# A change to a kernel

A Trainium2 kernel in raw Bass. Each change is traced through the code before it is run; then its result is given, and at the end why.

## The inputs

From the reference program:

~~~python
kernel_name = 'mk_gnn_resnorm_d4_gnn_r64_590b6a'
~~~

The reference program's inputs, by name, type and shape:

~~~text
x: float32 [50000, 256]
src: int32 [25000]
dst: int32 [25000]
edge_type_16: int32 [25000]
edge_type_24: int32 [25000]
edge_weight: float32 [25000]
L0_gnn_W: float32 [256, 512]
L0_gnn_gamma: float32 [256]
L0_gnn_beta: float32 [256]
L1_gnn_W1: float32 [16, 64, 4, 4]
L1_gnn_root1: float32 [256, 256]
L1_gnn_bias1: float32 [256]
L1_gnn_W2: float32 [16, 64, 4, 4]
L1_gnn_root2: float32 [256, 256]
L1_gnn_bias2: float32 [256]
L2_gnn_relation_emb: float32 [24, 256]
L2_gnn_fc_w: float32 [256, 512]
L2_gnn_fc_b: float32 [256]
L3_gnn_W1: float32 [256, 256]
L3_gnn_b1: float32 [256]
L3_gnn_W2: float32 [256, 256]
L3_gnn_b2: float32 [256]
~~~

## The kernel

This version passes the check below. Parts that the changes do not touch are left out, as marked.

~~~python
from contextlib import ExitStack
import math
import numpy as np
import concourse.bass as bass
from concourse import mybir
F32 = mybir.dt.float32
BF16 = mybir.dt.bfloat16
F16 = mybir.dt.float16
I32 = mybir.dt.int32
ALU = mybir.AluOpType
ACT = mybir.ActivationFunctionType
AX = mybir.AxisListType
P = 128
N_NODES, D, N_EDGES = 50000, 256, 25000
TILES = -(-N_NODES // P)
ROWS = TILES * P
RING = 8
HOP, OCT = 16, 8
ALL_ROWS = ROWS + HOP * P
PAIRS = RING // 2
EP, EC = P, 196
NO_NODE = TILES * P
MAIN = TILES + 1
# ... lines 24 to 27 left out
ROW = D + 2 * R2
GROUP = 32
CHUNK_RING = 8
CHUNK_SLOTS = 24
CHUNKS = -(-(N_EDGES // P + R1 + 1) // CHUNK_SLOTS) * CHUNK_SLOTS
MESSAGES = CHUNKS * P
EPS = 1e-5
FAR = 1 << 20
DST_BATCHES, DST_IN_TABLES = 26, 18
DST_BEFORE = DST_BATCHES + DST_IN_TABLES
SCATTERS_LATER = EC - DST_BEFORE
EMPTY = 1 << 16
RECORD_ROW = 1024
HOPS_FIXED = -(-TILES // HOP) - 1
# ... lines 42 to 47 stand in the diff
OTHER, NODE, KIND, WEIGHT, MESSAGE = range(5)
FIELDS = 5
LOAD, STORE, LAST = range(3)
class Graph:
    def __init__(self, sb, name, shares):
        self.meta = sb(f"{name}_meta", [P, ITEMS, FIELDS], F32)
        self.keep = sb(f"{name}_keep", [P, ITEMS], F32)
        if shares:
            self.first = sb(f"{name}_first", [P, ITEMS], F32)
            self.share = sb(f"{name}_share", [P, ITEMS], F32)
        self.table = sb(f"{name}_table", [1, 3, ITEMS], I32)
        self.groups = sb(f"{name}_groups", [1, 1], I32)
    def prepare(self, sb, name):
        self.buckets = {k: sb(f"{name}_{k}", [P, TILES + 1], I32 if k.startswith("int") else F32)
                        for k in ("count", "end", "base", "seed", "int", "int2")}
class Relations:
    def __init__(self, sb):
        self.index = sb("rel_index", [P, CHUNKS], I32)
        self.kind = sb("rel_kind", [1, CHUNKS], I32)
class Edges:
    def __init__(self, sb):
        self.records = sb("dst_records", [EP, EC, FIELDS], F32)
        self.places = sb("places", [EP, 2, EC], I32)
class Phase:
    def __init__(self, nc, name):
        self.nc, self.name, self.sems, self.ctx = nc, name, [], ExitStack()
# ... lines 74 to 82 left out
    def sb(self, name, shape, dt):
        return self.ctx.enter_context(self.nc.sbuf_tensor(f"{self.name}_{name}", shape, dt))
    def ps(self, name, shape, dt=F32):
        return self.ctx.enter_context(self.nc.psum_tensor(f"{self.name}_ps_{name}", shape, dt))
# ... lines 87 to 95 left out
class Landing:
    def __init__(self, sb, name, size=CHUNK_SLOTS * D):
        self.rows = sb(f"landing_{name}", [P, size], F32)
# ... lines 99 to 102 left out
def load_groups(eng, graph):
    return eng.value_load(graph.groups[0:1, 0:1], min_val=-(-TILES // RING), max_val=-(-MAX_ITEMS // RING))
def move_tiles(sp, graph, s, tiles, source, result, target, later=(), lead=0):
# ... lines 106 to 111 left out
    def load(stream, row, slot, used=None):
        buffer, origin, loaded, done, _ = stream
# ... lines 114 to 120 left out
    for slot in range(RING):
        sp.sem_inc(s["stored"][slot], 16)
    groups = load_groups(sp, graph)
    for stream in streams:
        for ahead in range(0, stream[4], RING):
# ... lines 126 to 142 left out
    for slot in range(RING):
# ... lines 144 to 148 left out
def gather_rows(pool, graph, s, index, gathered, source, extra=0, field=OTHER, count=N_NODES, between=None, wide=False, clear=False):
# ... lines 150 to 152 left out
        for slot in range(RING):
# ... lines 154 to 160 left out
        both = slice(slot, slot + 2)
# ... lines 162 to 167 left out
    groups = load_hops(pool, graph) * 2 if wide else load_groups(pool, graph)
    for pair in range(fixed * PAIRS):
        if pair >= PAIRS:
            pool.wait_ge(s[s["g_last"]], pair * 2 + 2 - RING)
        for item in (2 * pair, 2 * pair + 1):
# ... lines 173 to 189 left out
def ring_sems(ph, x_done, g_done="g_done", residual=False):
    s = {k: ph.sem(k) for k in ("zeroed", "out_ready", "passed", "index_copied")}
    s["in_x"] = [ph.sem(f"in_x{k}") for k in range(RING)]
    s["in_g"] = [ph.pool_dma_sem(f"in_g{k}") for k in range(PAIRS)]
    s["stored"] = [ph.sem(f"stored{k}") for k in range(RING)]
    if residual:
        s["in_res"] = [ph.sem(f"in_res{k}") for k in range(RING)]
        s["res_done"] = ph.sem("res_done")
    s["name"], s["x_done"], s["g_last"], s["ready_from"] = ph.name, x_done, g_done, 0
    return s
class Chain:
    def __init__(self, eng, sem):
        self.eng, self.sem, self.count = eng, sem, 0
    def step(self, instruction):
        self.count += 1
        instruction.then_inc(self.sem, 1)
        self.eng.wait_ge(self.sem, self.count)
class Scatter:
    LISTS = 20
    def __init__(self, pool, sems, target, place, source):
        self.pool, self.sems, self.target, self.place, self.source, self.sent = pool, sems, target, place, source, 0
# ... lines 211 to 214 left out
        self.pool.indirect_dma_start(self.target, bass.IndirectOffsetOnAxis(ap=self.place[:, column:column + 1], axis=0),
                                     self.source(column), None).then_inc(self.sems[part % 2], 16)
# ... lines 217 to 222 left out
class Constants:
    def __init__(self, sb):
        self.iota16 = sb("iota16", [P, TILES + 1], F16)
        self.iota = sb("iota", [P, TILES + 1], F32)
        self.item_id = sb("item_id", [P, ITEM_CHUNKS], F32)
        self.spare_i = sb("spare_i", [P, ITEM_CHUNKS], I32)
        self.spare = sb("spare", [P, ITEM_CHUNKS], F32)
        self.ones_row = sb("ones_row", [P, TILES + 1], F32)
        self.zero_row = sb("zero_row", [P, TILES + 1], BF16)
        self.ones = sb("ones", [P, P], F32)
        self.ones_b = sb("ones_b", [P, P], BF16)
        self.zeros_b = sb("zeros_b", [P, P], BF16)
        self.ident = sb("ident", [P, P], F32)
        self.ident_b = sb("ident_b", [P, P], BF16)
        self.before = sb("before", [P, P], BF16)
        self.not_before = sb("not_before", [P, P], BF16)
def make_constants(nc, c):
    with Phase(nc, "const") as ph:
        made, numbered, spared = ph.sem("made"), ph.sem("numbered"), ph.sem("spared")
# ... lines 242 to 269 left out
class Tables:
    KEEP = 3
    def __init__(self, ph, junk):
        self.ints = ph.sb("ints", [P, 2, 3, ITEM_CHUNKS], I32)
        self.vals = ph.sb("vals", [P, 2, 4, ITEM_CHUNKS], F32)
        self.tile_id = ph.sb("tile_id", [P, 2, ITEM_CHUNKS], F32)
        self.base, self.end, self.tmp, self.tmp2, self.main, self.tile = (
            ph.sb(k, [P, ITEM_CHUNKS], F32) for k in ("base", "end", "tmp", "tmp2", "main", "tile"))
        self.junk = junk
        self.gi = ph.sb("gi", [P, 2], I32)
    def make(self, dve, c, graphs, chain):
# ... lines 281 to 324 left out
    def turn(self, nc, sp, graphs, item_rows, s_rows, s_table):
# ... lines 326 to 341 left out
def sort_edges(nc, c, arrays, graphs, relations, edges, item_records, item_rows, w, parts, a):
# ... lines 343 to 345 left out
    RELATIONS = R1 + 1
    assert EC % BATCH == 0
    with Phase(nc, "sort") as ph:
# ... lines 349 to 351 left out
        spread = ph.sb("in_relation", [P, RELATIONS * EC], F32)
# ... lines 353 to 391 left out
        s_hot, s_hist, s_start = ph.sem("hot"), ph.sem("hist"), ph.sem("start")
# ... lines 393 to 402 left out
        with nc.Block() as block:
# ... lines 404 to 561 left out
            def _(act):
# ... lines 563 to 570 left out
                def clip(column):
# ... lines 572 to 577 left out
                    act.activation(chunk_hot[:, column % BATCH, :], chunk_far[:, k, :], ACT.Relu,
                                   scale=minus_named[:, column:column + 1], bias=named[:, column:column + 1]).then_inc(s_near, 1)
# ... lines 580 to 586 left out
            def _(pool):
                pads = graphs[0].meta
                pool.memset(pads[:, :, NODE:WEIGHT], -1.0)
                pool.memset(pads[:, :, WEIGHT], 0.0).then_inc(s_empty, 1)
# ... lines 591 to 602 left out
                        records.send(batch * BATCH + q)
                    if batch < DST_BATCHES:
                        by_dst.send(by_dst.sent)
                records.finish()
                by_dst.finish()
                assert by_dst.sent == DST_BEFORE
def pass_wait(eng, s, sem, value):
    eng.wait_ge(sem, value)
    eng.sem_inc(s["passed"], 1)
def one_hot(dve, c, graph, out, item, weight, sem):
# ... lines 613 to 624 stand in the diff
        eng.wait_ge(sem, self.number + 1)
    def wait_items(self, eng, sem):
        eng.wait_ge(sem, self.item + 2)
class WidePair(Pair):
    def __init__(self, group, n):
        super().__init__(group * 2, n)
        self.wide = 2 * n % HOP
        self.wide_lap = group + n // RING
    def each_wide(self):
        return [(self.item + q, self.slot + q, self.wide + q) for q in range(2)]
def keep_busy(pe, c, spare, n):
    for _ in range(n):
        pe.matmul(spare, c.ones_b[:], c.zero_row[:], start=True, stop=True)
def run_pairs(eng, graph, steps):
    groups = load_groups(eng, graph)
    for n in range(-max(ahead for _, ahead in steps), 0):
        for step, ahead in steps:
            if n + ahead >= 0:
                step(Pair(0, n + ahead))
    with eng.Fori(0, groups) as g:
# ... lines 645 to 650 stand in the diff
        for step, ahead in steps:
            if n + ahead >= 0:
                step(WidePair(0, n + ahead))
    with eng.Fori(0, hops) as g:
        for n in range(RING):
            for step, ahead in steps:
                step(WidePair(g, n + ahead))
class Norm:
    def __init__(self, ph, name, eps, slots=RING):
        self.sum, self.minus_mean, self.squares, self.sd, self.scale, self.bias = (
            ph.sb(f"{name}_{k}", [P, slots], F32) for k in ("sum", "minus_mean", "squares", "sd", "scale", "bias"))
        self.junk_slots = 2 if slots == RING else 4
        self.junk = ph.sb(f"{name}_junk", [P, self.junk_slots, D], F32)
        self.centred, self.squared, self.rooted, self.scaled, self.shifted = (
            ph.sem(f"{name}_{k}") for k in ("centred", "squared", "rooted", "scaled", "shifted"))
        self.eps = eps
    def centre(self, dve, pair):
        dve.tensor_scalar(self.minus_mean[:, pair.both], self.sum[:, pair.both], -1.0 / D, None, ALU.mult)\
            .then_inc(self.centred, 1)
    def square(self, act, pair, values):
        pair.wait(act, self.centred)
        for q, (j, k) in enumerate(pair.each()):
            if self.junk_slots == 4 and q >= 4:
                act.wait_ge(self.squared, j - 3)
            act.activation(self.junk[:, k % self.junk_slots, :], values[:, k, :], ACT.Square, bias=self.minus_mean[:, k:k + 1],
                           accum_out=self.squares[:, k:k + 1]).then_inc(self.squared, 1)
    def spread(self, act, pair, values):
        self.square(act, pair, values)
        pair.wait_items(act, self.squared)
        act.activation(self.sd[:, pair.both], self.squares[:, pair.both], ACT.Sqrt, scale=1.0 / D, bias=self.eps[:])\
            .then_inc(self.rooted, 1)
    def invert(self, dve, pair):
        pair.wait(dve, self.rooted)
        dve.reciprocal(self.scale[:, pair.both], self.sd[:, pair.both]).then_inc(self.scaled, 1)
    def shift(self, dve, pair):
        pair.wait(dve, self.scaled)
        dve.tensor_tensor(self.bias[:, pair.both], self.minus_mean[:, pair.both], self.scale[:, pair.both], ALU.mult)\
            .then_inc(self.shifted, 1)
    def apply(self, act, s, pair, result, values, scale=None, done=None):
        pass_wait(act, s, self.shifted, pair.number + 1)
        for _, k in pair.each():
            act.wait_ge(s["stored"][k], (pair.lap + 1) * 16)
            act.activation(result[:, k, 0:D], values[:, k, :], ACT.Identity,
# ... lines 694 to 700 stand in the diff
        spare = unused[:].rearrange("p i f -> p (i f)")
        scaled, shifted = (spare[:, n * RING * D:(n + 1) * RING * D].rearrange("p (k d) -> p k d", d=D) for n in range(2))
        both = ph.sb("both", [P, HOP, 2 * D], F32)
        x, x_t = both[:, :, 0:D], both[:, :, D:2 * D]
        index = ph.sb("index", [P, RING, 1], I32)
        hot = ph.sb("hot", [P, RING, P], F32)
        ps_a = [ph.ps(f"a{k}", [P, 2 * D])[:, 0:D] for k in range(2)]
        ps_b = [ph.ps(f"b{k}", [P, 2 * D])[:, 0:D] for k in range(4)]
        s = ring_sems(ph, "summed", "a_done")
        for k in ("made", "a_done", "acc", "b_done", "products", "scaled", "shifted", "summed", "cleared", "rest_cleared"):
# ... lines 711 to 714 left out
        with nc.Block() as block:
            @block.sync
            def _(sp):
# ... lines 718 to 721 left out
                def load(row, slot):
                    sp.dma_start(both[:, slot, :], x_both[bass.ds(row, P), :]).then_inc(in_both[slot], 16)
# ... lines 724 to 727 left out
                for slot in range(RING):
                    sp.sem_inc(s["stored"][slot], 16)
                hops = load_hops(sp, graph)
                with sp.Fori(0, hops) as g:
                    for half in range(2):
# ... lines 733 to 735 left out
                        for k in range(RING):
                            sp.wait_ge(s["summed"], first + (k + 1))
                            load(next_rows[k], half * RING + k)
                            sp.wait_ge(s["out_ready"], first + (k + 1))
                            sp.dma_start(x_out[bass.ds(rows[k], P), :], result[:, k, :]).then_inc(s["stored"][k], 16)
                for slot in range(RING):
                    sp.wait_ge(s["stored"][slot], (hops * 2 + 1) * 16)
                    sp.sem_inc(s["passed"], 1)
                for slot in range(HOP):
                    sp.wait_ge(in_both[slot], (hops + 1) * 16)
                    sp.sem_inc(s["passed"], 1)
            @block.gpsimd
# ... lines 748 to 754 stand in the diff
                assert by_dst.sent == SCATTERS_LATER
            @block.vector
            def _(dve):
                def make(pair):
                    for j, k in pair.each():
                        one_hot(dve, c, graph, hot[:, k, :], j, graph.meta[:, bass.ds(j, 1), WEIGHT], s["made"])
                def accumulate(pair):
                    for j, k in pair.each():
                        pass_wait(dve, s, s["a_done"], j + 1)
                        dve.wait_ge(s["acc"], j + 1)
                        dve.scalar_tensor_tensor(agg_t[:, k, :], agg_t[:, (k - 1) % RING, :],
                                                 graph.keep[:, bass.ds(j, 1)], ps_a[k % 2], ALU.mult, ALU.add)\
                            .then_inc(s["acc"], 1)
                        one_hot(dve, c, graph, hot[:, (k + 2) % RING, :], j + 2, graph.meta[:, bass.ds(j + 2, 1), WEIGHT],
                                s["made"])
                def centre_inner(pair):
                    pair.wait_items(dve, s["products"])
                    inner.centre(dve, pair)
                def combine(pair):
# ... lines 774 to 776 left out
                    pair.wait(dve, inner.scaled)
# ... lines 778 to 781 left out
                    for j, k, m in pair.each_wide():
                        pass_wait(dve, s, in_both[m], (pair.wide_lap + 1) * 16)
                        dve.wait_ge(s["shifted"], j + 1)
                        dve.scalar_tensor_tensor(summed[:, k, :], shifted[:, k, :], 0.0, x[:, m, :], ALU.max, ALU.add,
                                                 accum_out=outer.sum[:, k:k + 1]).then_inc(s["summed"], 1)
                def centre_outer(pair):
                    pair.wait_items(dve, s["summed"])
                    outer.centre(dve, pair)
                dve.memset(agg_t[:, RING - 1, :], 0.0).then_inc(s["zeroed"], 1)
# ... lines 791 to 794 left out
                dve.sem_inc(s["acc"], 1)
# ... lines 796 to 799 left out
            def _(act):
                def take(pair):
                    for j, k in pair.each():
                        act.wait_ge(s["b_done"], j + 1)
# ... lines 804 to 809 left out
            def _(pe):
                def gather_sum(pair):
# ... lines 812 to 818 left out
                def product(pair):
# ... lines 820 to 830 left out
def count_edges_and_message(nc, c, graphs, all_node_rows, relations, records, name, blocks, x_in, messages, landing):
# ... lines 832 to 839 left out
    graph, node_rows = graphs[1], all_node_rows[1]
    assert FAST % P == 0 and FIRST_LOOK + 2 * FAST_GROUPS <= PAIRS_ALL
    with Phase(nc, name) as ph:
        R = CHUNK_RING
        wide = ph.sb("wide", [P, 2, R1, P], F32)
        gathered, message = landing.slots(CHUNK_SLOTS), ph.sb("message", [P, R, D], F32)
        x_t = ph.sb("x_t", [P, R, D], F32)
# ... lines 847 to 849 left out
        hot = ph.sb("hot", [P, RING, P], BF16)
# ... lines 851 to 858 left out
        ps_x = [ph.ps(f"x{k}", [P, 2, D]) for k in range(2)]
# ... lines 860 to 863 left out
        s = {k: ph.sem(k) for k in ("made", "counted", "taken", "zeroed", "passed", "name_turned", "named", "named_out", "keyed",
                                    "summed", "hot_t", "kind2", "looked", "own", "shared", "chain", "last", "meta",
                                    "compared", "wide", "turned", "xt", "product", "message")}
# ... lines 867 to 870 left out
        with nc.Block() as block:
            @block.sync
            def _(sp):
# ... lines 874 to 895 left out
                groups = load_groups(sp, graph)
# ... lines 897 to 917 left out
            def _(pool):
                limit = pool.alloc_register(f"limit_{name}")
                pool.reg_mov(limit, N_NODES - 1)
                for chunk in range(CHUNKS):
                    slot = chunk % CHUNK_SLOTS
# ... lines 923 to 928 left out
            def _(dve):
# ... lines 930 to 932 left out
                def make(item, half):
                    quad = slice(half * HALF, (half + 1) * HALF)
                    dve.tensor_tensor(hot[:, quad, :], graph.meta[:, bass.ds(item, HALF), NODE].unsqueeze(2).broadcast_to([P, HALF, P]),
                                      c.iota[:, 0:P].unsqueeze(1).broadcast_to([P, HALF, P]), ALU.is_equal)
                    kinds(kind[:, quad, :], item, HALF).then_inc(s["made"], 1)
# ... lines 938 to 973 left out
                groups = load_groups(dve, graph)
                for n in ("own", "hot_t", "kind2"):
                    dve.sem_inc(s[n], FAST_GROUPS)
                dve.sem_inc(s["made"], 2 * FAST_GROUPS)
# ... lines 978 to 1008 left out
            def _(act):
# ... lines 1010 to 1016 left out
                groups = load_groups(act, graph)
# ... lines 1018 to 1027 left out
            def _(pe):
                regs = [pe.alloc_register(f"kind_{name}_{k}") for k in range(R)]
                last_regs = [pe.alloc_register(f"last{k}") for k in range(RING)]
                def turn(pair):
# ... lines 1032 to 1038 left out
                def product(pair, kinds):
# ... lines 1040 to 1078 left out
                groups = load_groups(pe, graph)
# ... lines 1080 to 1099 left out
def message_phase(nc, c, relations, name, blocks, x_in, messages, landing):
    with Phase(nc, name) as ph:
        R = CHUNK_RING
        wide = ph.sb("wide", [P, 2, R1, P], F32)
        gathered, message = landing.slots(CHUNK_SLOTS), ph.sb("message", [P, R, D], F32)
        x_t = ph.sb("x_t", [P, R, D], F32)
        ps_x = [ph.ps(f"x{k}", [P, 2, D]) for k in range(2)]
# ... lines 1107 to 1114 left out
        with nc.Block() as block:
# ... lines 1116 to 1129 left out
            def _(pool):
                limit = pool.alloc_register(f"limit_{name}")
                pool.reg_mov(limit, N_NODES - 1)
                for chunk in range(CHUNKS):
                    slot = chunk % CHUNK_SLOTS
# ... lines 1135 to 1140 left out
            def _(pe):
                regs = [pe.alloc_register(f"kind_{name}_{k}") for k in range(R)]
                def turn(lap, n):
# ... lines 1144 to 1149 left out
                def product(pair, n, kinds):
# ... lines 1151 to 1174 left out
                lap = CHUNKS // CHUNK_SLOTS - 1
# ... lines 1176 to 1182 left out
            def _(act):
                with act.Fori(0, laps) as lap:
                    for n in range(R // 2):
                        act.wait_ge(s_turned, lap * (R // 2) + (n + 1))
                        act.copy(x_t[:, 2 * n:2 * n + 2, :], ps_x[n % 2][:]).then_inc(s_xt, 1)
            @block.vector
            def _(dve):
# ... lines 1190 to 1192 left out
                with dve.Fori(1, laps) as lap:
                    for n in range(R // 2):
                        dve.wait_ge(s_stored[n], lap * 16)
                        dve.sem_inc(s_passed, 1)
                        dve.wait_ge(s_product, lap * (R // 2) + (n + 1))
                        dve.tensor_copy(message[:, 2 * n:2 * n + 2, :], ps_m[n % 2][:]).then_inc(s_message, 1)
def relation_layer(nc, c, graph, name, root, bias, eps, x_in, messages, x_out, landing, residual=None, project=None):
    with Phase(nc, name) as ph:
        gathered = landing.slots(RING)
        x, x_t, total, biased = (
            ph.sb(k, [P, RING, D], F32) for k in ("x", "x_t", "total", "biased"))
        result = ph.sb("result", [P, RING, D if project is None else ROW], F32)
        res, summed = (None, None) if residual is None else (ph.sb(k, [P, RING, D], F32) for k in ("res", "summed"))
        index = ph.sb("index", [P, RING, 1], I32)
        hot = ph.sb("hot", [P, RING, P], F32)
        if project is not None:
            heads = project
            y_t = ph.sb("y_t", [P, 4, D], F32)
            ps_y = [ph.ps(f"y{k}", [P, 2, D]) for k in range(2)]
            ps_p = [ph.ps(f"p{k}", [P, 2 * D])[:, 0:4 * R2].rearrange("p (k r) -> p k r", k=2) for k in range(2)]
        r = 0 if project is None else 2
        ps_x = [ph.ps(f"x{k}", [P, 2, D]) for k in range(2)]
        ps_b = [ph.ps(f"b{k}", [P, 2, D]) for k in range(2)]
        s = ring_sems(ph, "turned", "b_done", residual is not None)
        for k in ("made_hot", "turned", "xt", "b_done", "total", "biased", "summed", "applied", "y_turned", "yt", "projected"):
            s[k] = ph.sem(k)
        if project is not None:
            s["ready_from"] = 4
        norm = Norm(ph, "norm", eps) if residual is not None else None
        both_bias = bias[:].unsqueeze(1).broadcast_to([P, 2, D])
        with nc.Block() as block:
# ... lines 1224 to 1230 stand in the diff
            @block.vector
            def _(dve):
                def make_hot(pair):
                    for j, k in pair.each():
                        one_hot(dve, c, graph, hot[:, k, :], j, graph.share[:, bass.ds(j, 1)], s["made_hot"])
                def add_up(pair, q):
                    j, k = pair.each()[q]
                    if q == 0:
                        pass_wait(dve, s, s["b_done"], pair.item + 2)
                    dve.wait_ge(s["total"], j + 1)
                    dve.scalar_tensor_tensor(total[:, k, :], total[:, (k - 1) % RING, :],
                                             graph.keep[:, bass.ds(j, 1)], ps_b[k // 2 % 2][:, k % 2, :],
                                             ALU.mult, ALU.add).then_inc(s["total"], 1)
                def add_bias(pair):
                    if residual is None:
                        dve.wait_ge(s["total"], pair.item + 3)
                        dve.tensor_tensor(biased[:, pair.both, :], total[:, pair.both, :], both_bias, ALU.add)\
                            .then_inc(s["biased"], 1)
                    else:
                        for j, k in pair.each():
                            pass_wait(dve, s, s["in_res"][k], (pair.lap + 1) * 16)
                        dve.tensor_tensor(biased[:, pair.both, :], res[:, pair.both, :], both_bias, ALU.add)\
                            .then_inc(s["res_done"], 2)
                def add_residual(pair):
                    pass_wait(dve, s, s["res_done"], pair.item + 2)
                    for j, k in pair.each():
                        dve.wait_ge(s["total"], j + 2)
                        dve.scalar_tensor_tensor(summed[:, k, :], total[:, k, :], 1.0, biased[:, k, :], ALU.mult, ALU.add,
                                                 accum_out=norm.sum[:, k:k + 1]).then_inc(s["summed"], 1)
                def centre(pair):
                    pair.wait_items(dve, s["summed"])
                    norm.centre(dve, pair)
                def finish(pair):
                    pair.wait(dve, s["projected"])
                    dve.tensor_copy(result[:, pair.both, D:], ps_p[pair.slot // 2 % 2]).then_inc(s["out_ready"], 2)
# ... lines 1266 to 1270 left out
                if residual is None:
                    steps = [(lambda p: add_up(p, 0), 1), (make_hot, 3), (lambda p: add_up(p, 1), 1), (add_bias, 0)]
                else:
                    steps = [(lambda p: add_up(p, 0), r + 1), (add_bias, r + 2), (lambda p: add_up(p, 1), r + 1), (make_hot, r + 3),
# ... lines 1275 to 1278 left out
            def _(act):
                def evacuate(pair):
                    pair.wait_items(act, s["turned"])
                    for j, k in pair.each():
                        act.activation(x_t[:, k, :], ps_x[k // 2 % 2][:, k % 2, :], ACT.Copy,
                                       scale=graph.first[:, bass.ds(j, 1)]).then_inc(s["xt"], 1)
                def relu(pair):
                    pass_wait(act, s, s["biased"], pair.number + 1)
# ... lines 1287 to 1289 left out
                def evacuate_y(pair):
                    pair.wait(act, s["y_turned"])
                    q = slice(pair.slot % 4, pair.slot % 4 + 2)
                    act.copy(y_t[:, q, :], ps_y[pair.slot // 2 % 2][:]).then_inc(s["yt"], 1)
                if residual is None:
                    run_pairs(act, graph, ((evacuate, 4), (relu, 0)))
                else:
# ... lines 1297 to 1299 left out
                    steps = [(lambda p: norm.spread(act, p, summed), r), (evacuate, r + 4)]
# ... lines 1301 to 1303 left out
            def _(pe):
                def turn(pair):
                    if not isinstance(pair.number, int) or pair.number > 1:
                        pe.wait_ge(s["xt"], pair.item - 2)
                    for j, k in pair.each():
                        pe.wait_ge(s["in_x"][k], (pair.lap + 1) * 16)
# ... lines 1310 to 1312 left out
                        last.then_inc(s["turned"], 1)
                def products(pair):
# ... lines 1315 to 1317 left out
                    for j, k in pair.each():
                        sums = ps_b[k // 2 % 2][:, k % 2, :]
                        pe.wait_ge(s["xt"], j + 1)
                        for f in range(2):
                            pe.matmul(sums, x_t[:, k, f * P:(f + 1) * P], root[:, f, :], start=(f == 0), stop=False)
                        pe.wait_ge(s["in_g"][k // 2], (pair.lap + 1) * 32)
                        pe.matmul(sums, hot[:, k, :], gathered[:, k, :], start=False, stop=True).then_inc(s["b_done"], 1)
                def turn_y(pair):
                    pe.wait_ge(s["yt"], pair.number + 1)
                    pair.wait_items(pe, s["applied"])
                    for j, k in pair.each():
                        for f in range(2):
                            last = pe.transpose(ps_y[k // 2 % 2][:, k % 2, f * P:(f + 1) * P],
                                                result[:, k, f * P:(f + 1) * P], c.ident[:])
                    last.then_inc(s["y_turned"], 1)
                def project_y(pair):
                    pe.wait_ge(s["out_ready"], pair.item + 2)
                    pe.wait_ge(s["yt"], pair.number + 3)
# ... lines 1336 to 1339 left out
                    last.then_inc(s["projected"], 1)
                run_pairs(pe, graph, ((products, r + 2), (turn, r + 4)) + (((turn_y, 1), (project_y, 0)) if project else ()))
def interaction_layer(nc, c, graph, w1, w2, bias, eps, x_in, x_out, landing):
    with Phase(nc, "l3") as ph:
        gathered = landing.slots(RING)
        x, agg_t, x_t, mix_t, biased, leaky, summed, result = (
            ph.sb(k, [P, RING, D], F32) for k in ("x", "agg_t", "x_t", "mix_t", "biased", "leaky", "summed",
                                                  "result"))
        index = ph.sb("index", [P, RING, 1], I32)
        hot = ph.sb("hot", [P, RING, P], F32)
# ... lines 1350 to 1359 stand in the diff
        norm = Norm(ph, "norm", eps)
# ... lines 1361 to 1367 stand in the diff
            @block.vector
            def _(dve):
                def make(pair):
# ... lines 1371 to 1398 stand in the diff
                        .then_inc(s["guarded"], 1)
                def invert(pair):
                    pair.wait(dve, s["guarded"])
                    dve.reciprocal(inverse[:, pair.both], guarded[:, pair.both]).then_inc(s["inverted"], 1)
# ... lines 1403 to 1463 stand in the diff
LN_SCALE = 16
class InverseRoot:
    def __init__(self, ph, name):
        self.v, self.log, self.y, self.a, self.b, self.root = (
            ph.sb(f"{name}_{k}", [P, HOP], F32) for k in ("v", "log", "y", "a", "b", "root"))
        self.have_v, self.logged, self.first, self.s_a, self.s_b, self.done = (
            ph.sem(f"{name}_{k}") for k in ("have_v", "logged", "first", "s_a", "s_b", "done"))
    def guess(self, act, shift, pair):
        pair.wait(act, self.have_v)
        act.activation(self.log[:, pair.both], self.v[:, pair.both], ACT.Ln, scale=float(2 ** LN_SCALE)).then_inc(self.logged, 1)
        pair.wait(act, self.logged)
        act.activation(self.y[:, pair.both], self.log[:, pair.both], ACT.Exp, scale=-0.5, bias=shift[:])\
            .then_inc(self.first, 1)
    def square(self, dve, pair):
        pair.wait(dve, self.first)
        dve.tensor_tensor(self.a[:, pair.both], self.y[:, pair.both], self.y[:, pair.both], ALU.mult).then_inc(self.s_a, 1)
    def weigh(self, dve, pair):
        pair.wait(dve, self.s_a)
        dve.scalar_tensor_tensor(self.b[:, pair.both], self.a[:, pair.both], -0.5, self.v[:, pair.both], ALU.mult, ALU.mult)\
            .then_inc(self.s_b, 1)
    def improve(self, dve, pair):
        pair.wait(dve, self.s_b)
# ... lines 1486 to 1488 left out
class Octet:
    def __init__(self, group, n, general=None):
        self.number = group * 2 + n
        self.item = group * HOP + OCT * n
        self.base = OCT * (n % 2)
        self.half = n % 2
        self.lap = group + n // 2
        self.both = slice(self.base, self.base + OCT)
        self.dynamic = not isinstance(self.number, int)
        self.landing = self.half
        self.landings = self.lap + (1 - HOPS_FIXED + OCTETS_FIXED // LANDINGS)
        self.general = general if self.dynamic else self.number >= OCTETS_FIXED
        assert self.general is not None
        if not self.general and not self.dynamic:
            self.landing, self.landings = self.number % LANDINGS, self.number // LANDINGS + 1
        self.landed_at = slice(self.landing * OCT, (self.landing + 1) * OCT)
# ... lines 1505 to 1508 left out
    def each(self):
        return [(self.item + q, self.base + q) for q in range(OCT)]
    def after(self, n):
        return self.dynamic or self.number >= n
    def wait(self, eng, sem):
        eng.wait_ge(sem, self.number + 1)
    def wait_items(self, eng, sem):
        eng.wait_ge(sem, self.item + OCT)
# ... lines 1517 to 1521 left out
        for step, ahead in steps:
# ... lines 1523 to 1525 left out
        for step, ahead in steps:
# ... lines 1527 to 1533 left out
def attention_hop(nc, c, graph, name, node_rows, w, x_in, x_out, landing, residual=None):
    last_hop = residual is not None
    width = D if last_hop else ROW
    with Phase(nc, name) as ph:
        x = ph.sb("x", [P, HOP, width], F32)
        head = ph.sb("head", [P, HOP, R2], F32)
        gathered = landing.slots(LANDINGS * OCT, ROW)
# ... lines 1541 to 1545 left out
        chance, hot = ph.sb("chance", [P, OCT, P], F32), ph.sb("hot", [P, OCT, P], F32)
        z = ph.sb("z", [P, HOP, width], F32)
        result = ph.sb("result", [P, HOP, width], F32)
        both, own = ph.sb("both", [P, OCT, R2], F32), ph.sb("own", [P, OCT, R2], F32)
# ... lines 1550 to 1555 left out
        res = ph.sb("res", [P, OCT, D], F32) if last_hop else None
        ps_e = ph.ps("e", [P, OCT, P])
        ps_s = ph.ps("s", [P, 2 * D])
        ps_a = ps_s[:, 0:OCT * R2].rearrange("p (k r) -> p k r", r=R2)
# ... lines 1560 to 1567 left out
        def sums(q):
# ... lines 1569 to 1590 left out
        in_x, in_head, in_res = ([[ph.sem(f"{n}_{kind}{k}") for k in range(2)] for kind in ("fixed", "later")]
# ... lines 1592 to 1594 left out
        if last_hop:
            norm, inv2 = Norm(ph, "norm", None, HOP), InverseRoot(ph, "inv2")
        with nc.Block() as block:
# ... lines 1598 to 1736 left out
            def _(dve):
# ... lines 1738 to 1758 left out
                    dve.tensor_tensor(both[:], ps_a, gathered[:, o.landed_at, D:D + R2], ALU.add).then_inc(s["both"], 1)
# ... lines 1760 to 1767 left out
                def guard(o):
# ... lines 1769 to 1835 left out
                def centre(o):
# ... lines 1837 to 1862 left out
                if last_hop:
                    steps = [(add_residual, 0), (find_kinds, 3), (centre, 0), (scores, 2), (guard, 1), (part(add_self, 0), 1),
# ... lines 1865 to 1875 left out
                def measure(o, first, n):
                    for j, k in o.each()[first:first + n]:
                        if o.general:
                            act.wait_ge(s["added"], j + 2)
                        else:
                            act.wait_ge(s["mixed"], j + 1)
                        act.activation(squares[:, k % OCT, :], z[:, k, 0:D], ACT.Square, accum_out=total_sq[:, k:k + 1])\
                            .then_inc(s["squared"], 1)
# ... lines 1884 to 1908 left out
                def apply(o):
                    pass_wait(act, s, norm.shifted, o.number + 1)
                    for j, k in o.each()[SCALED_BY_DVE:]:
                        act.activation(result[:, k, :], result[:, k, :], ACT.Identity, scale=inv2.root[:, k:k + 1],
                                       bias=norm.bias[:, k:k + 1]).then_inc(s["out_ready"], 1)
# ... lines 1914 to 1942 left out
                def spread(o, h):
                    if h == 0:
                        o.wait(pe, s["score"])
                        o.wait(pe, s["masked"])
                    first = o.base + h * 4
                    if o.after(1):
                        pe.wait_ge(s["made"], o.number * 2 + (h - 1))
                    pe.matmul(ps_e[:, h * 4:h * 4 + 4, :], c.ident_b[:], mask[:, first:first + 4, :], start=True, stop=False)
                    for q in range(4):
                        last = pe.matmul(ps_e[:, h * 4 + q, :], score[:, first + q:first + q + 1].broadcast_to([P, P]),
                                         c.ident[:], start=False, stop=(q == 3))
                    if h == 1:
                        last.then_inc(s["e_done"], 1)
# ... lines 1956 to 1983 left out
    def __init__(self, sb):
        self.heads = sb("heads_w", [P, 2, 2 * R2], F32)
        self.heads_bias = sb("heads_bias", [P, OCT, R2], F32)
        self.l3 = [sb(f"l3_w{k}", [P, 2, D], F32) for k in range(2)]
        self.l3_bias = sb("l3_bias", [P, D], F32)
        self.eps = sb("eps", [P, 1], F32)
        self.shift = sb("shift", [P, 1], F32)
# ... lines 1991 to 1994 left out
        self.bias = [sb(f"l1_bias{k}", [P, D], F32) for k in range(2)]
class WeightParts:
    def __init__(self, sb):
        self.fc = sb("fc", [P, 2, 2 * D + 1], F32)
        self.rel = sb("rel", [P, 2, R2], F32)
        self.bias2 = sb("bias2", [P, D], F32)
# ... lines 2001 to 2051 left out
def build(nc, a, out):
    def dram(name, shape, dt=F32):
        return nc.dram_tensor(name, shape, dt).ap()
    with ExitStack() as ctx:
        def sb(name, shape, dt):
            return ctx.enter_context(nc.sbuf_tensor(name, shape, dt))
# ... lines 2058 to 2066 left out
        with ExitStack() as first:
            def sb_first(name, shape, dt):
                return first.enter_context(nc.sbuf_tensor(name, shape, dt))
# ... lines 2070 to 2122 left out
~~~

## The check

Each version is built for the chip and then run in the instruction-level simulator with its race detector on. The run must end, and the outputs must be finite and agree with the reference within bounds. A version can fail by a data race, a semaphore race, a deadlock, NaN or inf, wrong values, a read of memory that it has not written, or a refusal by the build. The simulator fills memory that was never written with NaN and refuses most reads of bytes that still belong to an earlier tile.

## Change 1, to the kernel above

~~~diff
--- before.py
+++ after.py
@@ -42,6 +42,7 @@
 OCTETS_FIXED = HOPS_FIXED * 2
 LATER = -(-MAX_ITEMS // RING) * RING + 3 * RING - OCTETS_FIXED * OCT
 LANDINGS = 3
+PAIRS_FIXED = OCTETS_FIXED * OCT // 2
 assert OCTETS_FIXED % LANDINGS == 0
 assert EMPTY > NO_NODE and MAIN % OCT == 0 and EP * EC - N_EDGES <= P
 assert EP * EC >= N_EDGES and max(R1, R2) < GROUP and ITEMS <= RECORD_ROW
@@ -613,12 +614,14 @@
     dve.tensor_scalar(out, c.iota[:, 0:P], graph.meta[:, bass.ds(item, 1), NODE],
                       weight, ALU.is_equal, ALU.mult).then_inc(sem, 1)
 class Pair:
-    def __init__(self, group, n):
+    def __init__(self, group, n, general=None):
         self.number = group * PAIRS + n
         self.item = group * RING + 2 * n
         self.slot = 2 * n % RING
         self.lap = group + n // PAIRS
         self.both = slice(self.slot, self.slot + 2)
+        self.bank = self.slot // 2 % 2
+        self.general = general if general is not None else isinstance(self.number, int) and self.number >= PAIRS_FIXED
     def each(self):
         return [(self.item + q, self.slot + q) for q in range(2)]
     def wait(self, eng, sem):
@@ -645,6 +648,25 @@
         for n in range(PAIRS):
             for step, ahead in steps:
                 step(Pair(g, n + ahead))
+def run_split_pairs(eng, graph, steps):
+    most = max(ahead for _, ahead in steps)
+    looped = (PAIRS_FIXED - most) // PAIRS
+    groups = load_groups(eng, graph)
+    for n in range(-most, 0):
+        for step, ahead in steps:
+            if n + ahead >= 0:
+                step(Pair(0, n + ahead))
+    with eng.Fori(0, looped) as g:
+        for n in range(PAIRS):
+            for step, ahead in steps:
+                step(Pair(g, n + ahead, general=False))
+    for n in range(looped * PAIRS, PAIRS_FIXED):
+        for step, ahead in steps:
+            step(Pair(0, n + ahead))
+    with eng.Fori(PAIRS_FIXED // PAIRS, groups) as g:
+        for n in range(PAIRS):
+            for step, ahead in steps:
+                step(Pair(g, n + ahead, general=True))
 def run_wide_pairs(eng, graph, steps):
     hops = load_hops(eng, graph)
     for n in range(-max(ahead for _, ahead in steps), 0):
@@ -694,7 +716,7 @@
                            scale=(self.scale if scale is None else scale)[:, k:k + 1], bias=self.bias[:, k:k + 1])\
                 .then_inc(s["out_ready"] if done is None else done, 1)
 def mean_layer(nc, c, graph, w, gamma, beta, eps, x_in, x_both, x_out, edges, records, landing, unused):
-    PAIRS_FIXED = TILES // RING * PAIRS
+    PAIRS_UNROLLED = TILES // RING * PAIRS
     with Phase(nc, "l0") as ph:
         gathered = landing.slots(RING)
         agg_t, products, summed, result = (ph.sb(k, [P, RING, D], F32) for k in ("agg_t", "products", "summed", "result"))
@@ -748,7 +770,7 @@
             def _(pool):
                 by_dst = Scatter(pool, s_records, records[:], edges.places[:, 1, :], lambda column: edges.records[:, column, :])
                 def between(pair):
-                    for n in range(pair * SCATTERS_LATER // PAIRS_FIXED, (pair + 1) * SCATTERS_LATER // PAIRS_FIXED):
+                    for n in range(pair * SCATTERS_LATER // PAIRS_UNROLLED, (pair + 1) * SCATTERS_LATER // PAIRS_UNROLLED):
                         by_dst.send(DST_BEFORE + n)
                 gather_rows(pool, graph, s, index, gathered, x_in, extra=2, between=between, wide=True, clear=True)
                 by_dst.finish()
@@ -1224,7 +1246,7 @@
             @block.sync
             def _(sp):
                 later = () if residual is None else ((res, residual, s["in_res"], s["res_done"], 4 + 2 * r),)
-                move_tiles(sp, graph, s, x, x_in, result, x_out, later, lead=4 + 2 * r)
+                move_tiles(sp, graph, s, x, x_in, result, x_out, later, lead=4 + 2 * r if later else 6)
             @block.gpsimd
             def _(pool):
                 gather_rows(pool, graph, s, index, gathered, messages, field=MESSAGE, count=MESSAGES)
@@ -1350,10 +1372,10 @@
         squares = ph.sb("squares", [P, 2, D], F32)
         square_sum, length, guarded, inverse = (ph.sb(k, [P, RING], F32) for k in ("square_sum", "length", "guarded",
                                                                                    "inverse"))
-        ps_a = [ph.ps(f"a{k}", [P, 2 * D])[:, 0:D] for k in range(2)]
-        ps_x = [ph.ps(f"x{k}", [P, 2 * D])[:, 0:D] for k in range(2)]
-        ps_b = [ph.ps(f"b{k}", [P, 2 * D])[:, 0:D] for k in range(4)]
-        s = ring_sems(ph, "summed", "a_done")
+        res = ph.sb("res", [P, RING, D], F32)
+        ps_a, ps_x, ps_b = ([ph.ps(f"{n}{k}", [P, 2, D]) for k in range(2)] for n in "axb")
+        both_bias = bias[:].unsqueeze(1).broadcast_to([P, 2, D])
+        s = ring_sems(ph, "turned", "a_done", residual=True)
         for k in ("made", "turned", "a_done", "acc", "xt", "mix", "b_done", "biased", "leaky", "squared", "rooted",
                   "guarded", "inverted", "summed"):
             s[k] = ph.sem(k)
@@ -1361,7 +1383,7 @@
         with nc.Block() as block:
             @block.sync
             def _(sp):
-                move_tiles(sp, graph, s, x, x_in, result, x_out, lead=2)
+                move_tiles(sp, graph, s, x, x_in, result, x_out, ((res, x_in, s["in_res"], s["summed"], 2),), lead=8)
             @block.gpsimd
             def _(pool):
                 gather_rows(pool, graph, s, index, gathered, x_in, extra=2)
@@ -1371,28 +1393,30 @@
                     for j, k in pair.each():
                         one_hot(dve, c, graph, hot[:, k, :], j, graph.meta[:, bass.ds(j, 1), WEIGHT], s["made"])
                 def accumulate(pair):
+                    if not pair.general:
+                        return
+                    pass_wait(dve, s, s["a_done"], pair.item + 2)
                     for j, k in pair.each():
-                        pass_wait(dve, s, s["a_done"], j + 1)
                         dve.wait_ge(s["acc"], j + 1)
                         dve.scalar_tensor_tensor(agg_t[:, k, :], agg_t[:, (k - 1) % RING, :],
-                                                 graph.keep[:, bass.ds(j, 1)], ps_a[k % 2], ALU.mult, ALU.add)\
+                                                 graph.keep[:, bass.ds(j, 1)], ps_a[pair.bank][:, k % 2, :], ALU.mult, ALU.add)\
                             .then_inc(s["acc"], 1)
-                        one_hot(dve, c, graph, hot[:, (k + 2) % RING, :], j + 2, graph.meta[:, bass.ds(j + 2, 1), WEIGHT],
-                                s["made"])
                 def mix(pair):
-                    pair.wait_items(dve, s["xt"])
-                    for j, k in pair.each():
-                        dve.wait_ge(s["acc"], j + 2)
-                        dve.scalar_tensor_tensor(mix_t[:, k, :], x_t[:, k, :], 1.0, agg_t[:, k, :], ALU.add, ALU.mult)\
-                            .then_inc(s["mix"], 1)
+                    pass_wait(dve, s, s["xt"], pair.number + 1)
+                    if pair.general:
+                        dve.wait_ge(s["acc"], pair.item + 3)
+                        sums = agg_t[:, pair.both, :]
+                    else:
+                        pair.wait_items(dve, s["a_done"])
+                        sums = ps_a[pair.bank][:]
+                    dve.scalar_tensor_tensor(mix_t[:, pair.both, :], x_t[:, pair.both, :], 1.0, sums, ALU.add, ALU.mult)\
+                        .then_inc(s["mix"], 1)
                 def activate(pair):
-                    for j, k in pair.each():
-                        dve.wait_ge(s["b_done"], j + 1)
-                        dve.tensor_tensor(biased[:, k, :], ps_b[k % 4], bias[:], ALU.add).then_inc(s["biased"], 1)
-                    for j, k in pair.each():
-                        dve.wait_ge(s["biased"], j + 1)
-                        dve.scalar_tensor_tensor(leaky[:, k, :], biased[:, k, :], 0.2, biased[:, k, :], ALU.mult, ALU.max)\
-                            .then_inc(s["leaky"], 1)
+                    pair.wait_items(dve, s["b_done"])
+                    dve.tensor_tensor(biased[:, pair.both, :], ps_b[pair.bank][:], both_bias, ALU.add).then_inc(s["biased"], 1)
+                    pair.wait(dve, s["biased"])
+                    dve.scalar_tensor_tensor(leaky[:, pair.both, :], biased[:, pair.both, :], 0.2, biased[:, pair.both, :],
+                                             ALU.mult, ALU.max).then_inc(s["leaky"], 1)
                 def guard(pair):
                     pair.wait(dve, s["rooted"])
                     dve.tensor_scalar(guarded[:, pair.both], length[:, pair.both], 1e-12, None, ALU.max)\
@@ -1403,61 +1427,67 @@
                 def add(pair):
                     pair.wait(dve, s["inverted"])
                     for j, k in pair.each():
-                        dve.scalar_tensor_tensor(summed[:, k, :], leaky[:, k, :], inverse[:, k:k + 1], x[:, k, :],
+                        pass_wait(dve, s, s["in_res"][k], (pair.lap + 1) * 16)
+                        dve.scalar_tensor_tensor(summed[:, k, :], leaky[:, k, :], inverse[:, k:k + 1], res[:, k, :],
                                                  ALU.mult, ALU.add, accum_out=norm.sum[:, k:k + 1]).then_inc(s["summed"], 1)
                 def centre(pair):
                     pair.wait_items(dve, s["summed"])
                     norm.centre(dve, pair)
                 dve.memset(agg_t[:, RING - 1, :], 0.0).then_inc(s["zeroed"], 1)
-                make(Pair(0, 0))
                 dve.wait_ge(s["zeroed"], 1)
-                dve.sem_inc(s["acc"], 1)
-                run_pairs(dve, graph, ((guard, 1), (mix, 3), (invert, 1), (activate, 2), (add, 1),
-                                       (lambda p: norm.invert(dve, p), 0), (lambda p: norm.shift(dve, p), 0),
-                                       (accumulate, 5), (centre, 1)))
+                dve.sem_inc(s["acc"], 2 * PAIRS_FIXED + 1)
+                run_split_pairs(dve, graph, ((guard, 1), (mix, 4), (invert, 1), (activate, 2), (add, 1),
+                                             (lambda p: norm.invert(dve, p), 0), (lambda p: norm.shift(dve, p), 0),
+                                             (make, 6), (accumulate, 5), (centre, 1)))
             @block.scalar
             def _(act):
                 def evacuate(pair):
+                    pair.wait_items(act, s["turned"])
+                    act.copy(x_t[:, pair.both, :], ps_x[pair.bank][:]).then_inc(s["xt"], 1)
+                def measure(pair):
+                    pair.wait(act, s["leaky"])
                     for j, k in pair.each():
-                        act.wait_ge(s["turned"], j + 1)
-                        act.copy(x_t[:, k, :], ps_x[k % 2]).then_inc(s["xt"], 1)
-                def measure(pair):
-                    for j, k in pair.each():
-                        act.wait_ge(s["leaky"], j + 1)
                         act.activation(squares[:, k % 2, :], leaky[:, k, :], ACT.Square, accum_out=square_sum[:, k:k + 1])\
                             .then_inc(s["squared"], 1)
                     pair.wait_items(act, s["squared"])
                     act.activation(length[:, pair.both], square_sum[:, pair.both], ACT.Sqrt).then_inc(s["rooted"], 1)
-                run_pairs(act, graph, ((lambda p: norm.spread(act, p, summed), 0), (measure, 2), (evacuate, 4),
-                                       (lambda p: norm.apply(act, s, p, result, summed), 0)))
+                run_split_pairs(act, graph, ((lambda p: norm.spread(act, p, summed), 0), (measure, 2), (evacuate, 5),
+                                             (lambda p: norm.apply(act, s, p, result, summed), 0)))
             @block.tensor
             def _(pe):
+                def later(pair, n):
+                    return not isinstance(pair.number, int) or pair.number >= n
                 def gather_sum(pair):
+                    if later(pair, 2):
+                        pe.wait_ge(s["mix"], pair.number - 1)
                     for j, k in pair.each():
                         pe.wait_ge(s["in_g"][k // 2], (pair.lap + 1) * 32)
                         pe.wait_ge(s["made"], j + 1)
                         for f in range(2):
-                            last = pe.matmul(ps_a[k % 2][:, f * P:(f + 1) * P], gathered[:, k, f * P:(f + 1) * P],
+                            last = pe.matmul(ps_a[pair.bank][:, k % 2, f * P:(f + 1) * P], gathered[:, k, f * P:(f + 1) * P],
                                              hot[:, k, :], start=True, stop=True)
                         last.then_inc(s["a_done"], 1)
                 def turn(pair):
+                    if later(pair, 2):
+                        pe.wait_ge(s["xt"], pair.number - 1)
                     for j, k in pair.each():
                         pe.wait_ge(s["in_x"][k], (pair.lap + 1) * 16)
                         for f in range(2):
-                            last = pe.transpose(ps_x[k % 2][:, f * P:(f + 1) * P], x[:, k, f * P:(f + 1) * P], c.ident[:])
+                            last = pe.transpose(ps_x[pair.bank][:, k % 2, f * P:(f + 1) * P], x[:, k, f * P:(f + 1) * P], c.ident[:])
                         last.then_inc(s["turned"], 1)
                 def product(pair):
-                    pair.wait_items(pe, s["xt"])
+                    if later(pair, 2):
+                        pe.wait_ge(s["biased"], pair.number - 1)
+                    pair.wait(pe, s["xt"])
+                    pair.wait(pe, s["mix"])
                     for j, k in pair.each():
+                        sums = ps_b[pair.bank][:, k % 2, :]
                         for i in range(2):
-                            pe.matmul(ps_b[k % 4], x_t[:, k, i * P:(i + 1) * P], w1[:, i, :], start=(i == 0), stop=False)
-                    for j, k in pair.each():
-                        pe.wait_ge(s["mix"], j + 1)
+                            pe.matmul(sums, x_t[:, k, i * P:(i + 1) * P], w1[:, i, :], start=(i == 0), stop=False)
                         for i in range(2):
-                            last = pe.matmul(ps_b[k % 4], mix_t[:, k, i * P:(i + 1) * P], w2[:, i, :], start=False,
-                                             stop=(i == 1))
+                            last = pe.matmul(sums, mix_t[:, k, i * P:(i + 1) * P], w2[:, i, :], start=False, stop=(i == 1))
                         last.then_inc(s["b_done"], 1)
-                run_pairs(pe, graph, ((product, 3), (turn, 4), (gather_sum, 5)))
+                run_split_pairs(pe, graph, ((product, 3), (turn, 5), (gather_sum, 5)))
 MASK = -1e30
 FLOOR = -1e29
 TINY = 1e-24
~~~

### Trace

1. The hunks, in order.
- Module: `PAIRS_FIXED = OCTETS_FIXED * OCT // 2`.
- `Pair`: gains `general` and `bank = slot // 2 % 2`.
- `run_split_pairs`: new driver with a fixed loop, an unrolled part and a general loop.
- `mean_layer`: its local constant is renamed `PAIRS_UNROLLED`.
- `relation_layer`: `lead` becomes 6 when `later` is empty.
- `interaction_layer` buffers: new `res`; `ps_a`, `ps_x`, `ps_b` become two [P, 2, D] tensors each; `x_done` is `turned`; residual semaphores are added.
- Its sync queue: a `res` stream with lead 2; x lead 8.
- Its DVE: pairwise `mix` and `activate`, conditional `accumulate`, `make` at 6, `acc` seeded with 2·PAIRS_FIXED+1.
- Its ACT: pairwise `evacuate` at 5; `measure` waits per pair.
- Its PE: reuse waits on `mix`, `xt`, `biased`; `turn` at 5.

2. Constants. TILES = 391, HOPS_FIXED = 25-1 = 24, OCTETS_FIXED = 48, PAIRS_FIXED = 192 (items 0..383). The old local value is 391 // 8 * 4 = 192, so even an unprinted use of that name in `mean_layer` would get the same number. `WidePair` calls `super().__init__(group * 2, n)` and takes the default `general`.

3. Does the driver cover every pair once? DVE: most = 6, looped = 186 // 4 = 46, so the prologue runs n = -6..-1, the loop n = 0..183, the unrolled part 184..191 and the general loop starts at 192. ACT and PE: most = 5, 187 // 4 = 46, the same split. The largest pair marked `general=False` is 183+6 = 189 < 192. In the unrolled part `Pair(0, n + ahead)` is static and compares with 192. `load_groups` has minimum 49, so the last loop runs at least once. Covered.

4. The `acc` counts. `sem_inc(s["acc"], 385)` follows the `zeroed` wait. The first general `accumulate` is pair 192, item 384: wait 385, met; it reads `agg_t` slot 7, which the memset zeroed, so no NaN enters. Two increments give 387, and `mix` waits `item + 3` = 387. `accumulate(192)` runs at n = 187, `mix(192)` at n = 188. Is 385 too large an increment? The kernel already has `act.wait_ge(s["added"], j + 2)` only for general octets, whose items start at 384, which needs a seed of that size or equivalent increments. No printed line refuses it.

5. Is skipping `keep` valid for items below 384? It needs one item per tile there. The lines that build `keep` are left out. `attention_hop` waits on `mixed` rather than `added` when not `o.general`, over the same 384 items, so the layout is meant to give this. Pair 192 starting from zero also needs `keep` to be zero at item 384, or the zero to be the right predecessor. Item 384 is still one of the tile items below MAIN = 392. The values rest on this layout.

6. PSUM. Each [P, 2, 256] fp32 tensor is 2048 bytes, one bank; six banks in all. `ps_x`: `turn(p)` waits `xt >= p-1`, so `evacuate(p-2)` has finished with that bank. `ps_a`: `gather_sum(p)` waits `mix >= p-1`; `mix(p-2)` is the last reader, directly when fixed and after `accumulate(p-2)` when general. `ps_b`: `product(p)` waits `biased >= p-1`, now one increment per pair. The readers wait for both items through `turned`, `a_done` and `b_done` before touching a bank. For p = 0 and 1 the bank is unused, and the dynamic pairs start at 3 or more.

7. Do the start flags harm a neighbour in the bank? The Trainium skill's PSUM page says a `first_mm` matmul clears bits over the whole 2 KiB bank, not data. In `product` the four matmuls of item k finish before item k+1 starts with `start=True`, so the closed half keeps its data. In `gather_sum` each half is one start and stop matmul. Nothing accumulates across a clear.

8. SBUF ring reuse, distance four pairs.
- `hot`: `make(p)` at DVE n = p-6 comes after `mix(p-2)` in the same trip, which saw `a_done` of pair p-2, or followed an `accumulate` that did. So `gather_sum(p-4)` is done.
- `x_t`: `evacuate(p)` at ACT n = p-5 comes after `measure(p-3)`; `leaky` for p-3 follows `b_done` of p-3, thus `product(p-4)` and, through its wait, `mix(p-4)`. First case p = 4, n = -1: `measure(1)` runs. Closed.
- `mix_t`: `mix(p)` at n = p-4 follows `activate(p-3)` at n = p-5, which waited for `b_done` past p-4.
- `length`: `measure(p)` at n = p-2 follows `apply(p-3)`, which waited for `shifted` of p-3, issued by DVE after `guard(p-4)`.
- `leaky`: `activate(p)` follows `guard(p-1)`, so the squares of p-4 are read.
- `agg_t` slots are rewritten after an `a_done` wait that implies the older `mix`.

9. Deadlock? `mix(p)` at DVE n = p-4 needs `evacuate(p)`, ACT n = p-5, which follows `measure(p-3)`, needing `activate(p-3)` at DVE n = p-5: earlier. `product(p)` at PE n = p-3 needs that mix. `activate(p)` at DVE n = p-2 needs it: PE n = p-3, whose predecessors are `turn(p+1)` and `gather_sum(p+1)` at n = p-4; these need `evacuate(p-1)`, `mix(p-1)` (DVE n = p-5) and `make(p+1)` (DVE n = p-5). All earlier. `guard(p)` at DVE n = p-1 needs `measure(p)` at ACT n = p-2, which needs `leaky` from DVE n = p-2. Prologue: `make(0)` at -6, `gather_sum(0)` at -5, `mix(0)` at -4. No cycle.

10. The streams. `move_tiles` is mostly left out; the printed sibling uses fit a rule where step j reloads item j+8+lead after done reaches j+lead+1, so done must total groups·8+lead. `turned` at ahead 5 totals groups·8+10, lead 8 fits. `summed` at ahead 1 totals groups·8+2, lead 2 fits exactly. The relation layer without residual turns at ahead 4, total groups·8+8, lead 6 fits. At step 2n the sync queue needs turned ≥ 2n+9, pair n+4, PE trip n-1, before the output of trip n. Lead 8 already occurs there with `project`. The first `res` extras need `add(0)`, which needs x pairs 0..3 or so and `res` items 0 and 1; the x extras come first and depend only on `turned`. `res` is written by DMA and `add` waits `in_res[k] >= (lap+1)*16` before reading.

11. Operands and bounds. For fixed pairs `mix` has one PSUM input and one SBUF input; `activate` has the same with `both_bias`, a broadcast that `relation_layer` builds too. Both write SBUF. `make` at 6 reads items up to groups·8+11, the same top as the former `j + 2` at ahead 5. `res` adds 8 KiB per partition; the layer's rings are nine of 8 KiB plus hot 4, squares 2 and norm junk 2, with the landing shared. `mean_layer` holds four such rings, a 32 KiB `both`, and `hot`, so the figures are similar, but the full total cannot be formed.

12. Weighing. No printed line shows a missing order or a short count. The riskiest new access is `mix` reading `ps_a[pair.bank]` directly while PE refills two pairs later, closed by `pe.wait_ge(s["mix"], pair.number - 1)`. What remains open is the unprinted part of `move_tiles`, the `keep` layout and space. The forecast is a pass.

Verdict before the run: it passes the check (chance of passing: 82 in 100).

### Result

The version passed the check. It also gave the right result on a Trainium2 chip.

## Why change 1 passed

A near version failed with a data race:

~~~text
PsumBankConflict: PSUM bank conflict (core 0): DVE READ(l3_ps_a0) and the earlier PE WRITE(l3_ps_a0) both use PSUM bank 0, partitions 0-31, and nothing orders them: the earlier instruction is PE instruction #18518 and engine DVE is only synchronized with PE instructions through #18516.
Prior Instruction I-50450 :  PE Matmult out=[dt.float32@l3_ps_a0_set+384:[[512, 128], [1, 128]]] in=[dt.float32@l3_hot_set+128:[[1024, 128], [1, 128]], dt.float32@landing_last_set+384:[[7296, 128], [1, 128]]] start_tensor_calc=True stop_tensor_calc=True tile_size=(128, 128) tile_position=(0, 0)  update:S[l3_a_done]++1
[cut]
~~~

From that version to this one:

~~~diff
--- before.py
+++ after.py
@@ -1396,6 +1396,6 @@
                     if not pair.general:
                         return
+                    pass_wait(dve, s, s["a_done"], pair.item + 2)
                     for j, k in pair.each():
-                        pass_wait(dve, s, s["a_done"], j + 1)
                         dve.wait_ge(s["acc"], j + 1)
                         dve.scalar_tensor_tensor(agg_t[:, k, :], agg_t[:, (k - 1) % RING, :],
~~~

The change packs two items into one bank: `ps_a` becomes `[P, 2, D]` fp32, 2048 bytes, and `gather_sum` writes halves `k % 2`. Before it, `ps_a[k % 2]` gave adjacent items separate banks, so waiting `j + 1` per item was enough.

Now DVE must not read item j while PE still writes item j+1. The PSUM skill page says that two engines in one bank × quadrant collide even at disjoint columns. `pass_wait(dve, s, s["a_done"], pair.item + 2)` before the loop in `accumulate` makes both items complete first. Fixed pairs get the same from `pair.wait_items(dve, s["a_done"])` in `mix`. Refill is held by `pe.wait_ge(s["mix"], pair.number - 1)`.

The near version waited `j + 1` inside the loop. Its message shows the result: the write at `l3_ps_a0_set+384` is the second half (256) with f = 1 (128), and `l3_hot_set+128` is slot 1. DVE was ordered only through #18516, likely the even item's last matmul, while #18518 wrote the odd item. The read is likely `accumulate`'s for the even item. The first such pair is 192, items 384 and 385; the message does not print the pair. The near version's chip behaviour is not run.

The trace in hindsight. Step 6 decided it: "The readers wait for both items" before touching a bank, which is the property that the near version loses in `accumulate`. It did not quote that wait, and step 12 ranked the direct read of `ps_a[pair.bank]` in `mix`, closed by PE's refill wait, as riskiest instead. Step 4 leaned on a guess about `added`; step 5 on the left-out lines that build `keep`; step 10 on the left-out body of `move_tiles`; step 11 could not total the space. The pass settles the large `acc` increment, the stream leads and the space for this build, and the fixed-item sums for these inputs.

To carry over. When per-item PSUM tiles are merged so that two items share a bank, check that each reader waits for the last PE write of both items before its first read, including a reader that still loops item by item.
